# A change to a kernel

A Trainium2 kernel in raw Bass. Each change is traced through the code before it is run; then its result is given, and at the end why.

## The inputs

From the reference program:

~~~python
kernel_name = 'mk_adaln_d1_jaxref_r8_6d238c'
~~~

The reference program's inputs, by name, type and shape:

~~~text
L0_attn_x: float32 [1, 2048, 128]
L0_attn_Wq: float32 [128, 128]
L0_attn_bq: float32 [128]
L0_attn_Wk: float32 [128, 128]
L0_attn_bk: float32 [128]
L0_attn_Wv: float32 [128, 128]
L0_attn_bv: float32 [128]
L0_ffn_Wqkv: float32 [6, 128, 3072]
L0_ffn_q_scale: float32 [6, 64]
L0_ffn_k_scale: float32 [6, 64]
L0_ffn_Wo: float32 [6, 1024, 128]
L0_ffn_ln_g: float32 [6, 128]
L0_ffn_ln_b: float32 [6, 128]
L0_ffn_W1: float32 [6, 128, 682]
L0_ffn_b1: float32 [6, 682]
L0_ffn_W2: float32 [6, 341, 128]
L0_ffn_b2: float32 [6, 128]
L0_c: float32 [1, 128]
L0_wmod: float32 [128, 768]
~~~

## The kernel

This version passes the check below. Parts that the changes do not touch are left out, as marked.

~~~python
from contextlib import ExitStack
import numpy as np
import concourse.bass as bass
from concourse import mybir
F32 = mybir.dt.float32
BF16 = mybir.dt.bfloat16
I32 = mybir.dt.int32
ALU = mybir.AluOpType
ACT = mybir.ActivationFunctionType
AX = mybir.AxisListType
P = 128
T = 2048
NT = T // P
L = 6
H = 16
DH = 64
W = 32
NW = P // W
PR = H // 2
NK = 2 * W
FI = 341
FCH = [(0, 128), (128, 128), (256, 85)]
E = L * NT
BANK = 512
BIG = 1.0e30
MAGIC = 0x5F3759DF
LN_EPS = 1e-5
NORM_EPS2 = 1e-24
FILL, UNROLL = 6, 2
LAST = E + 5
STAGE = 4
def shape_tables():
# ... lines 33 to 41 left out
    carry = np.tile(base ** (P / (W // 2)), P // len(base))[:, None]
# ... lines 43 to 54 left out
def program(nc, x, wq, bq, wk, bk, wv, bv, wqkv, qs, ks, wo, lng, lnb, w1, b1, w2, b2, c, wmod,
            eye, tab, maskt, diagt, carryt, out):
    SCALE = float(P) ** -0.5
    ctx = ExitStack()
    with ctx:
        def sb(name, *shape, dt=F32):
            return ctx.enter_context(nc.sbuf_tensor(name, [P, *shape], dt))
        def sem(name):
            return ctx.enter_context(nc.semaphore(name))
        ident = sb("ident", P)
        diag = sb("diag", P)
        maskb = sb("maskb", NT * NK, dt=BF16)
        identb = sb("identb", P, dt=BF16)
        tabb = sb("tabb", NT * 4 * DH)
        wqk = sb("wqk", 2 * 2048)
        w1b = sb("w1b", 2 * 2 * FI)
        b1b = sb("b1b", 2 * 2 * FI)
        w2b = sb("w2b", 2 * 3 * P)
        scl = sb("scl", 2 * 4 * DH)
        wvo = sb("wvo", L * H * P)
        PAD = W + 1
# ... lines 76 to 82 left out
        def cols(n):
            at[0] += n
            return small[:, at[0] - n:at[0]]
# ... lines 86 to 94 left out
        ri_, carry = cols(16), cols(1)
# ... lines 96 to 98 left out
        smax, rsum, dummy = cols(16), cols(16), cols(2)
# ... lines 100 to 111 left out
        def buf(n):
            off[0] += n
            return arena[:, off[0] - n:off[0]]
# ... lines 115 to 120 left out
        QT, KT = buf(1024), buf(PR * (P + W))
        sm, pr, pT = buf(1024), buf(1024), buf(1024)
        ysb = [buf(1024), buf(1024)]
        osb, xs2, xn2, xnT, x2c = buf(P), buf(P), buf(P), buf(P), buf(P)
        gate, gel, ha, hh = (vtok[:, FI * i:FI * i + FI] for i in range(4))
        hT_, fsb = vtok[:, 4 * FI:4 * FI + 3 * P], vtok[:, 4 * FI + 3 * P:4 * FI + 4 * P]
        QT3 = QT.rearrange("p (a t) -> p a t", a=PR)
        KT3 = KT.rearrange("p (a t) -> p a t", a=PR)
        pT3 = pT.rearrange("p (a t) -> p a t", a=PR)
        ps = ctx.enter_context(nc.psum_tensor("ps", [P, 8 * BANK], F32))
        pj = ps[:, 0:1024]
        tp = ps[:, 1024:2048]
        sy = ps[:, 2048:3072]
        b6 = ps[:, 3072:3584]
        b7 = ps[:, 3584:4096]
        s_x, s_cw, s_wl, s_small = sem("s_x"), sem("s_cw"), sem("s_wl"), sem("s_small")
        s_id, s_wqk, s_w1, s_b1, s_w2 = sem("s_id"), sem("s_wqk"), sem("s_w1"), sem("s_b1"), sem("s_w2")
        s_scl, s_tab, s_msk, s_lnp = sem("s_scl"), sem("s_tab"), sem("s_msk"), sem("s_lnp")
        s_wst = [sem("s_wst%d" % i) for i in range(STAGE)]
        s_out = sem("s_out")
        v_ch = sem("v_ch")
        a_sig, v_silu, t_mod, v_mod = sem("a_sig"), sem("v_silu"), sem("t_mod"), sem("v_mod")
        v_xn, t_xT, t_xnT, a_x1, a_hT = sem("v_xn"), sem("t_xT"), sem("t_xnT"), sem("a_x1"), sem("a_hT")
        t_q, t_k, t_v, a_qk, v_v = sem("t_q"), sem("t_k"), sem("t_v"), sem("a_qk"), sem("v_v")
        t_wvT, a_wvT, t_m, a_m = sem("t_wvT"), sem("a_wvT"), sem("t_m"), sem("a_m")
        t_s, v_nm, a_e = sem("t_s"), sem("v_nm"), sem("a_e")
        t_mr, v_mrow, t_mc, v_mcol, a_gs, v_z, t_z, v_vs = (sem("t_mr"), sem("v_mrow"), sem("t_mc"), sem("v_mcol"),
                                                    sem("a_gs"), sem("v_z"), sem("t_z"), sem("v_vs"))
        t_av, v_x1, t_x1t, v_xn2, t_x2T, a_xa = (sem("t_av"), sem("v_x1"), sem("t_x1t"), sem("v_xn2"),
                                                 sem("t_x2T"), sem("a_xa"))
        g_init, a_bf = sem("g_init"), sem("a_bf")
        v_fin, t_fin, a_fin = sem("v_fin"), sem("t_fin"), sem("a_fin")
        names = ("g_h g_tab g_qr g_kr g_krn g_sq g_pn g_kcar "
                 "t_tq t_tk t_xw t_pq t_pk t_sc t_pT t_y0 t_y1 t_o t_to t_x2 t_xnt t_hg t_ha t_th t_w2 t_tf "
                 "a_sqq a_sqk a_QT a_KT a_ex a_pT a_y0 a_y1 a_gel a_xs a_xd a_xs2 a_xw a_os a_f a_hd a_xnT "
                 "v_xb v_qq v_xa v_ssq v_mx v_sub v_bn v_kk v_ssk v_gate v_ha v_rs v_lnx v_sum v_ri")
        S = {n: sem("p" + n) for n in names.split()}
        block = ctx.enter_context(nc.Block())
        def need(eng, name, e):
            if isinstance(e, int):
                e = min(e, E - 1)
                if e + ahead.get(name, 0) < 0:
                    return
            eng.wait_ge(S[name], e + (ahead.get(name, 0) + 1))
        ahead = {"v_xa": NT}
        def apart(eng):
            eng.wait_ge(s_id, 16)
        def live(e):
            return not isinstance(e, int) or 0 <= e < E
        def run(eng, step, end=E):
            for n in range(FILL):
                step(n, n % 2)
            with eng.Fori(FILL, end, UNROLL) as i:
                for u in range(UNROLL):
                    step(i + u, u)
            for n in range(end, LAST):
                step(n, n % 2)
        def tile_of(e):
            return e % NT
        def layer_of(e):
            return e // NT
        def slot_of(e):
            return (e // NT) % 2
        @block.sync
        def _(sp):
            sp.dma_start(xtok, x[0].rearrange("(t p) d -> p t d", p=P)).then_inc(s_x, 16)
            sp.dma_start(ident[:, :], eye).then_inc(s_id, 16)
            sp.dma_start(ccol, c).then_inc(s_cw, 16)
            sp.dma_start(wmod_s, wmod).then_inc(s_cw, 16)
            sp.dma_start(wq_s, wq).then_inc(s_wl, 16)
            sp.dma_start(wk_s, wk).then_inc(s_wl, 16)
            sp.dma_start(wv_s, wv).then_inc(s_wl, 16)
            sp.dma_start(bqc, bq.rearrange("(d a) -> d a", a=1)).then_inc(s_wl, 16)
            sp.dma_start(bkc, bk.rearrange("(d a) -> d a", a=1)).then_inc(s_wl, 16)
            sp.dma_start(bvr, bv.partition_broadcast(P)).then_inc(s_wl, 16)
            sp.dma_start(diag[:, :], diagt).then_inc(s_wl, 16)
            for l in range(L):
                if l >= STAGE:
                    sp.wait_ge(t_m, 2 * (l - STAGE + 1))
                sp.dma_start(wv_st[l % STAGE], wqkv[l, :, 2048:3072]).then_inc(s_wst[l % STAGE], 16)
                sp.dma_start(wo_st[l % STAGE].rearrange("p (a d) -> p a d", a=PR),
                             wo[l].rearrange("(a p) d -> p a d", p=P)).then_inc(s_wst[l % STAGE], 16)
            sp.dma_start(tabb[:, :], tab).then_inc(s_tab, 16)
            sp.dma_start(carry, carryt).then_inc(s_lnp, 16)
            sp.dma_start(lngT, lng).then_inc(s_lnp, 16)
            sp.dma_start(lnbT, lnb).then_inc(s_lnp, 16)
            sp.dma_start(b2T, b2).then_inc(s_lnp, 16)
            def layer_weights(l):
                o = (l % 2)
                def dst(t, n):
                    return t[:, bass.ds(o * n, n)]
                sp.dma_start(dst(wqk, 2048), wqkv[l, :, 0:2048]).then_inc(s_wqk, 16)
                sp.dma_start(dst(w1b, 2 * FI), w1[l]).then_inc(s_w1, 16)
                sp.dma_start(dst(b1b, 2 * FI), b1[l].partition_broadcast(P)).then_inc(s_b1, 16)
                w2d = dst(w2b, 3 * P)
                for j, (k0, kn) in enumerate(FCH):
                    sp.dma_start(w2d[0:kn, j * P:(j + 1) * P], w2[l, k0:k0 + kn, :]).then_inc(s_w2, 16)
                for j, (r, lo) in enumerate(((qs, 0), (qs, 1), (ks, 0), (ks, 1))):
                    sd = dst(scl, 4 * DH)
                    if lo == 0:
                        sp.dma_start(sd[:, j * DH:(j + 1) * DH], r[l].partition_broadcast(P)).then_inc(s_scl, 16)
                    else:
                        for a in range(2):
                            sp.dma_start(sd[:, j * DH + 32 * a:j * DH + 32 * a + 32],
                                         r[l, 32 - 32 * a:64 - 32 * a].partition_broadcast(P)).then_inc(s_scl, 16)
            layer_weights(0)
            sp.wait_ge(t_s, NT)
            for s_, v_ in ((s_wqk, 16), (s_w1, 16), (s_b1, 16), (s_w2, 48), (s_scl, 96)):
                sp.wait_ge(s_, v_)
            layer_weights(1)
            sp.wait_ge(t_av, 4)
            sp.dma_start(sm, maskt).then_inc(s_msk, 16)
            with sp.Fori(2, L) as l:
                through = sp.snap(l * NT - (NT - 1))
                apart(sp)
                sp.wait_ge(S["t_w2"], through)
                layer_weights(l)
            for i in range(4):
# ... lines 239 to 243 left out
        def _(pe):
            mm = nc.tensor.matmul
            def tr(o, i, n=P):
                return nc.tensor.transpose(o, i, ident[0:n, 0:n])
            pe.wait_ge(s_cw, 32)
            pe.wait_ge(v_silu, 1)
            for j in range(6):
                last = mm(b7[:, j:j + 1], wmod_s[:, j * P:(j + 1) * P], silu, start=True, stop=True)
            last.then_inc(t_mod, 1)
            pe.wait_ge(s_x, 16)
            pe.wait_ge(s_id, 16)
            for t in range(NT):
                last = tr(ps[:, P * t:P * t + P], xtok[:, t, :])
# ... lines 257 to 259 left out
            for t in range(NT):
# ... lines 261 to 263 left out
                if t % 4 == 3:
                    last.then_inc(t_xnT, 1)
            pe.wait_ge(s_wl, 112)
            for j in range(4):
                pe.wait_ge(a_x1, j + 1)
                pe.wait_ge(a_hT, j + 1)
                mm(ps[:, 512 * j:512 * j + 512], wq_s, hT[:, 512 * j:512 * j + 512],
                   start=True, stop=True).then_inc(t_q, 1)
            for j in range(4):
                mm(ps[:, T + 512 * j:T + 512 * j + 512], wk_s, hT[:, 512 * j:512 * j + 512],
                   start=True, stop=True).then_inc(t_k, 1)
            for t in range(NT):
                if t % 4 == 0:
# ... lines 277 to 280 left out
            def wv_transposes(l):
                pe.wait_ge(s_wst[l % STAGE], 32 * (l // STAGE + 1))
                if l >= 2:
                    pe.wait_ge(a_wvT, l - 1)
                for p in range(PR):
                    last = tr(ps[:, 1024 * (l % 2) + P * p:1024 * (l % 2) + P * p + P],
                              wv_st[l % STAGE][:, P * p:P * p + P])
                last.then_inc(t_wvT, 1)
# ... lines 289 to 313 left out
            pe.wait_ge(v_mrow, 1)
            tr(ps[0:1, 0:P], mcol).then_inc(t_mr, 1)
            pe.wait_ge(v_mrow, 2)
            mm(ps[:, 512:513], ones[0:1, :], mrow[0:1, 0:1], start=True, stop=True).then_inc(t_mc, 1)
            pe.wait_ge(v_z, 1)
            mm(ps[:, 1024:1025], ones, zc, start=True, stop=True).then_inc(t_z, 1)
            pe.wait_ge(v_vs, 1)
            def to_tokens(j):
                pe.wait_ge(v_x1, j + 1)
                for t in range(4 * j, 4 * j + 4):
                    last = tr(ps[:, T + P * t:T + P * t + P], x1[:, P * t:P * t + P])
                last.then_inc(t_x1t, 1)
            def to_channels(j):
                pe.wait_ge(v_xn2, 4 * j + 4)
                for t in range(4 * j, 4 * j + 4):
                    last = tr(ps[:, P * t:P * t + P], xntok[:, t, :])
                last.then_inc(t_x2T, 1)
            for j in range(4):
                for s in range(4 * j + 4):
# ... lines 333 to 336 left out
                    if j and s == 3:
                        to_tokens(j - 1)
                last.then_inc(t_av, 1)
            to_tokens(3)
            for j in range(4):
                to_channels(j)
            def project(n, u, part, j):
                return mm(pj[:, 512 * j:512 * j + 512], xs[u][:, W:],
                          wqk[:, bass.ds(slot_of(n) * 2048 + (1024 * part + 512 * j), 512)],
                          start=True, stop=True)
            def masks(e):
                m = maskb[:, bass.ds(tile_of(e) * NK, NK)][:, None, :].broadcast_to([P, PR, NK])
                for r in range(2):
                    mm(sy[:, 512 * r:512 * r + 512].rearrange("p (a k) -> p a k", k=NK), identb[:, :], m,
                       start=True, stop=False)
            def scores(pairs):
                for p in pairs:
                    for j in range(NW):
                        for r in range(2):
                            last = mm(sy[W * j:W * j + W, 512 * r + NK * p:512 * r + NK * p + NK],
                                      QT3[DH * r:DH * r + DH, p, W * j:W * j + W],
                                      KT3[DH * r:DH * r + DH, p, W * j:W * j + NK],
                                      start=False, stop=(p == PR - 1))
                return last
            def values(u, r, o):
                for j in range(NW):
                    last = mm(o[:, 256 * j:256 * j + 256].rearrange("p (a q) -> p a q", a=PR),
                              xw[u][DH * r:DH * r + DH, P * j:P * j + P],
                              pT3[DH * r:DH * r + DH, :, W * j:W * j + W], start=True, stop=True)
                return last
            def output(e, r):
                for p in range(PR):
                    last = mm(b7[:, 0:P], ysb[r][:, P * p:P * p + P],
                              wvo[:, bass.ds(layer_of(e) * (H * P) + (r * PR + p) * P, P)],
                              start=(r == 1 and p == 0), stop=(r == 0 and p == PR - 1))
                return last
            def step(n, u):
# ... lines 374 to 389 left out
                if live(n - 5):
                    need(pe, "a_hd", n - 5)
                    pe.wait_ge(s_w2, (layer_of(n - 5) + 1) * 48)
                    for j, (k0, kn) in enumerate(FCH):
                        last = mm(b6[:, 384:512], hT_[0:kn, P * j:P * j + P],
                                  w2b[0:kn, bass.ds(slot_of(n - 5) * 3 * P + P * j, P)],
                                  start=(j == 0), stop=(j == 2))
                    last.then_inc(S["t_w2"], 1)
                if live(n - 1):
                    need(pe, "a_y0", n - 3)
                    masks(n - 1)
                if live(n - 1):
                    apart(pe)
                    need(pe, "a_KT", n - 1)
                    need(pe, "g_kcar", n - 1)
                    scores(range(0, 4))
                if live(n - 5):
                    need(pe, "a_f", n - 5)
                    tr(b6[:, 0:P], fsb).then_inc(S["t_tf"], 1)
                if live(n - 3):
                    need(pe, "a_os", n - 3)
                    tr(b7[:, 0:P], osb).then_inc(S["t_to"], 1)
                if live(n):
                    need(pe, "a_sqq", n)
# ... lines 414 to 418 left out
                if live(n - 4):
                    need(pe, "v_lnx", n - 4)
                    need(pe, "v_xb", n - 3)
                    tr(b7[:, P:2 * P], xn2).then_inc(S["t_xnt"], 1)
                if live(n - 1):
                    scores(range(5, 6))
# ... lines 425 to 430 left out
                if live(n - 1):
                    scores(range(6, 8)).then_inc(S["t_sc"], 1)
                if live(n - 4):
                    need(pe, "a_xnT", n - 4)
                    need(pe, "v_xa", n - 5)
                    pe.wait_ge(s_w1, (layer_of(n - 4) + 1) * 16)
                    mm(b6[:, 0:FI], xnT, w1b[:, bass.ds(slot_of(n - 4) * 2 * FI + FI, FI)],
                       start=True, stop=True).then_inc(S["t_hg"], 1)
                if live(n - 3):
                    need(pe, "a_xs2", n - 3)
                    need(pe, "a_xnT", n - 4)
                    tr(b7[:, 2 * P:3 * P], xs2).then_inc(S["t_x2"], 1)
                if live(n - 2):
                    need(pe, "a_pT", n - 2)
                    need(pe, "a_xw", n - 2)
                    values(u, 1, tp).then_inc(S["t_y1"], 1)
                if live(n - 4):
                    need(pe, "v_gate", n - 4)
                    mm(b6[:, 0:FI], xnT, w1b[:, bass.ds(slot_of(n - 4) * 2 * FI, FI)],
                       start=True, stop=True).then_inc(S["t_ha"], 1)
                if live(n - 1):
                    need(pe, "a_xd", n - 1)
                    need(pe, "v_bn", n - 3)
                    need(pe, "a_xnT", n - 4)
                    for j in range(NW):
                        last = tr(b7[:, P * j:P * j + P], xd[:, P * j:P * j + P])
                    last.then_inc(S["t_xw"], 1)
                if live(n - 2):
                    need(pe, "v_sub", n - 1)
                    values(u, 0, sy).then_inc(S["t_y0"], 1)
                if live(n - 4):
                    need(pe, "g_h", n - 4)
                    need(pe, "v_ha", n - 4)
                    for j, (k0, kn) in enumerate(FCH):
                        last = tr(b6[0:kn, P * j:P * j + P], hh[:, k0:k0 + kn])
                    last.then_inc(S["t_th"], 1)
                if live(n):
                    need(pe, "g_qr", n)
                    need(pe, "a_y1", n - 2)
                    for p in range(PR):
                        last = tr(tp[:, P * p:P * p + P], qc[:, P * p:P * p + P])
                    last.then_inc(S["t_tq"], 1)
                if live(n - 2):
                    need(pe, "a_xw", n - 1)
                    need(pe, "a_y1", n - 2)
                    output(n - 2, 1)
            pe.wait_ge(a_xa, 4)
            pe.wait_ge(g_init, 3)
            pe.wait_ge(a_bf, 1)
            run(pe, step)
            for i in range(4):
                pe.wait_ge(v_fin, i + 1)
                for t in range(4 * i, 4 * i + 4):
                    last = tr(ps[:, P * t:P * t + P], x1[:, P * t:P * t + P])
                last.then_inc(t_fin, 1)
        @block.scalar
        def _(act):
            A = nc.scalar.activation
            def heads_first(ap):
                return ap.rearrange("d (a j q) -> d j a q", j=NW, a=PR)
            def by_window(ap):
                return ap.rearrange("d (j a q) -> d j a q", j=NW, a=PR)
            act.wait_ge(s_cw, 32)
            A(sig, ccol, ACT.Exp, scale=-1.0).then_inc(a_sig, 1)
            for j in range(4):
                act.wait_ge(t_xT, j + 1)
                A(x1[:, 512 * j:512 * j + 512], ps[:, 512 * j:512 * j + 512], ACT.Copy).then_inc(a_x1, 1)
            act.wait_ge(v_mod, 1)
            for j in range(4):
                act.wait_ge(t_xnT, j + 1)
                A(hT[:, 512 * j:512 * j + 512], ps[:, T + 512 * j:T + 512 * j + 512], ACT.Identity,
                  scale=ca1, bias=modT[:, 0:1]).then_inc(a_hT, 1)
            act.wait_ge(s_wl, 112)
            for j in range(4):
                act.wait_ge(t_q, j + 1)
# ... lines 506 to 511 left out
            act.wait_ge(t_wvT, 1)
            A(wvT[0], ps[:, 0:1024], ACT.Copy).then_inc(a_wvT, 1)
            for l in range(L):
                if l + 1 < L:
# ... lines 516 to 518 left out
                    k = (l + 1) % 2
                    A(wvT[k], ps[:, 1024 * k:1024 * k + 1024], ACT.Copy).then_inc(a_wvT, 1)
                for r in range(2):
                    act.wait_ge(t_m, 2 * l + r + 1)
                    A(wvo[:, (2 * l + r) * PR * P:(2 * l + r + 1) * PR * P], ps[:, T + 1024 * r:T + 1024 * r + 1024],
                      ACT.Copy).then_inc(a_m, 1)
            act.wait_ge(v_v, 4)
            for s in range(NT):
                act.wait_ge(v_nm, s + 1)
                base = T * (s % 2)
                A(arena[:, eoff[s]:eoff[s + 1]], ps[:, base + P * s:base + T], ACT.Exp,
                  scale=SCALE, bias=negm[:, s:s + 1], accum_out=esum[:, s:s + 1]).then_inc(a_e, 1)
            act.wait_ge(v_mcol, 1)
            A(gs, mx, ACT.Exp, scale=SCALE, bias=mcol).then_inc(a_gs, 1)
            act.wait_ge(g_init, 3)
            for j in range(4):
                act.wait_ge(t_x2T, j + 1)
                A(xa[:, PAD + 512 * j:PAD + 512 * j + 512], ps[:, 512 * j:512 * j + 512], ACT.Identity,
                  scale=cb1, bias=modT[:, 3:4]).then_inc(a_xa, 1)
            def shifted_input(e, u):
                need(act, "v_xa", e - NT)
                need(act, "a_xd", e - 2)
                need(act, "t_pk", e - 2)
                o = tile_of(e) * P + (PAD - W)
                A(xs[u][0:64, :], xa[0:64, bass.ds(o, P + W)], ACT.Copy)
                A(xs[u][64:128, :], xa[64:128, bass.ds(o - 1, P + W)], ACT.Copy).then_inc(S["a_xs"], 1)
            def step(n, u):
                if live(n - 3):
                    need(act, "t_o", n - 3)
                    need(act, "t_to", n - 4)
                    A(osb, b7[:, 0:P], ACT.Copy).then_inc(S["a_os"], 1)
                if live(n - 1):
                    need(act, "t_tk", n - 1)
                    need(act, "g_kcar", n - 1)
                    A(KT3[:, :, W:], tp.rearrange("p (a t) -> p a t", a=PR), ACT.Copy).then_inc(S["a_KT"], 1)
                if live(n - 5):
                    need(act, "t_w2", n - 5)
                    need(act, "t_tf", n - 6)
                    A(fsb, b6[:, 384:512], ACT.Copy).then_inc(S["a_f"], 1)
                if live(n + 1):
                    shifted_input(n + 1, 1 - u)
                if live(n):
                    need(act, "v_qq", n)
                    need(act, "v_ssq", n - 1)
                    A(sqq, pj, ACT.Square).then_inc(S["a_sqq"], 1)
                if live(n - 4):
                    A(dummy[:, 0:1], ones[:, 0:1], ACT.Gelu)
                if live(n - 3):
# ... lines 567 to 569 left out
                    A(xs2[0:64, :], xb[0:64, bass.ds(t3 * P + 1, P)], ACT.Copy)
                    A(xs2[64:128, :], xb[64:128, bass.ds(t3 * P, P)], ACT.Copy).then_inc(S["a_xs2"], 1)
                if live(n - 4):
                    need(act, "t_xnt", n - 4)
                    need(act, "t_ha", n - 5)
                    l4 = layer_of(n - 4)
                    A(xnT, b7[:, P:2 * P], ACT.Identity, scale=lngT[:, bass.ds(l4, 1)],
                      bias=lnbT[:, bass.ds(l4, 1)]).then_inc(S["a_xnT"], 1)
                if live(n - 2):
                    need(act, "t_pT", n - 2)
                    need(act, "t_y0", n - 3)
                    A(pT, tp, ACT.Copy).then_inc(S["a_pT"], 1)
                if live(n):
                    need(act, "v_kk", n)
                    need(act, "v_ssk", n - 1)
                    A(sqk, pj, ACT.Square).then_inc(S["a_sqk"], 1)
                if live(n - 4):
                    need(act, "v_gate", n - 4)
                    need(act, "g_h", n - 5)
                    A(gel, gate, ACT.Gelu).then_inc(S["a_gel"], 1)
                if live(n - 2):
                    need(act, "t_y1", n - 2)
                    need(act, "t_o", n - 3)
                    A(heads_first(ysb[1]), by_window(tp), ACT.Copy).then_inc(S["a_y1"], 1)
                if live(n - 1):
                    need(act, "t_xw", n - 1)
                    need(act, "t_y0", n - 3)
                    A(xw[1 - u], b7, ACT.Copy).then_inc(S["a_xw"], 1)
                if live(n):
                    need(act, "a_xs", n)
                    need(act, "t_xw", n - 1)
                    v = xs[u]
                    keys = bass.AP(v.tensor, v.offset, [v.ap[0], (W, NW), (0, 2), (1, NK)])
                    A(xd.rearrange("p (j r k) -> p j r k", j=NW, r=2), keys, ACT.Copy).then_inc(S["a_xd"], 1)
                if live(n - 1):
                    A(dummy[:, 1:2], ones[:, 0:1], ACT.Exp)
                if live(n - 2):
                    need(act, "t_y0", n - 2)
                    A(heads_first(ysb[0]), by_window(sy), ACT.Copy).then_inc(S["a_y0"], 1)
                if live(n - 4):
                    need(act, "t_th", n - 4)
                    need(act, "t_w2", n - 5)
                    A(hT_[:, 0:2 * P], b6[:, 0:2 * P], ACT.Copy)
                    A(hT_[0:85, 2 * P:3 * P], b6[0:85, 2 * P:3 * P], ACT.Copy).then_inc(S["a_hd"], 1)
                if live(n):
                    need(act, "t_tq", n)
                    need(act, "t_sc", n - 1)
                    A(QT, tp, ACT.Copy).then_inc(S["a_QT"], 1)
                if live(n - 1):
                    need(act, "g_sq", n - 1)
                    need(act, "t_pT", n - 2)
                    A(pr, sm, ACT.Exp).then_inc(S["a_ex"], 1)
            act.wait_ge(s_msk, 16)
            act.wait_ge(s_id, 16)
            A(maskb[:, :], sm, ACT.Copy)
            A(identb[:, :], ident[:, :], ACT.Copy).then_inc(a_bf, 1)
            act.wait_ge(s_lnp, 64)
            act.wait_ge(g_init, 3)
            shifted_input(0, 0)
            run(act, step, E - UNROLL)
            for i in range(4):
                act.wait_ge(t_fin, i + 1)
                A(arena[:, 2048 + 512 * i:2560 + 512 * i], ps[:, 512 * i:512 * i + 512], ACT.Copy).then_inc(a_fin, 1)
        @block.vector
        def _(dve):
            V = nc.vector
# ... lines 636 to 651 left out
            def link(ins):
                chained[0] += 1
                ins.then_inc(v_ch, 1)
                dve.wait_ge(v_ch, chained[0])
# ... lines 656 to 659 left out
            link(V.memset(ones, 1.0))
            dve.wait_ge(s_x, 16)
            def layer_stats(src, tiles):
                a, b = tiles[0], tiles[-1] + 1
                for t in tiles:
                    last = V.bn_stats(bnst[:, 6 * t:6 * t + 6], src(t))
                link(last)
                for t in tiles:
                    last = V.bn_aggr(bnmv[:, 2 * t:2 * t + 2], bnst[:, 6 * t:6 * t + 6])
                link(last)
                var = bnmv.rearrange("p (t k) -> p t k", k=2)[:, a:b, 1]
                link(V.tensor_scalar(nw_x[:, 0:b - a], var, LN_EPS, None, ALU.add))
                for r in rsqrt(b - a, nw_x[:, 0:b - a], rs16[:, a:b], link):
                    link(r)
            layer_stats(lambda t: xtok[:, t, :], range(NT))
            for t in range(NT):
                V.tensor_scalar(xntok[:, t, :], xtok[:, t, :], bnmv[:, 2 * t:2 * t + 1], rs16[:, t:t + 1],
                                ALU.subtract, ALU.mult).then_inc(v_xn, 1)
            dve.wait_ge(t_mod, 1)
            link(V.tensor_copy(modT, b7[:, 0:6]))
# ... lines 680 to 687 left out
            V.scalar_tensor_tensor(out=gbf, in0=tmpb[:, 1:2], scalar=-1.0, in1=tmpa[:, 1:2],
                                   op0=ALU.add, op1=ALU.mult).then_inc(v_mod, 1)
            dve.wait_ge(s_wl, 112)
            for j in range(4):
# ... lines 692 to 727 left out
            CH = 14
            start = chained[0]
            def heads(ap):
                return ap.rearrange("p (h w d) -> p h w d", h=H, w=2)
            def rot(ap):
                return heads(ap)[:, :, ::-1, :]
            def table(u, k):
                return tabs[u][:, DH * k:DH * k + DH].rearrange("p (w d) -> p w d", w=2)[:, None, :, :]\
                    .broadcast_to([P, H, 2, DH // 2])
            def step(n, u):
                count = [0]
                def linked():
                    dve.wait_ge(v_ch, n * CH + (start + count[0]))
                def link_on(times=1):
                    for _ in range(times):
                        if count[0] > 0:
                            linked()
                        chain[count[0]]().then_inc(v_ch, 1)
                        count[0] += 1
# ... lines 747 to 766 left out
                if live(n - 2):
                    need(dve, "a_ex", n - 2)
                    need(dve, "g_pn", n - 3)
                    V.tensor_reduce(rsum, pr.rearrange("p (h k) -> p h k", h=H), AX.X, ALU.add)\
                        .then_inc(S["v_sum"], 1)
                    need(dve, "v_sum", n - 2)
                    V.reciprocal(ri_, rsum).then_inc(S["v_ri"], 1)
                if live(n):
                    need(dve, "t_pq", n)
# ... lines 776 to 778 left out
                if live(n):
                    V.tensor_tensor(heads(qsn), rot(pj), table(u, 1), ALU.mult).then_inc(S["v_qq"], 1)
                if live(n - 5):
                    need(dve, "t_tf", n - 5)
                    need(dve, "a_xs", n - 4)
                    t5 = tile_of(n - 5)
                    V.scalar_tensor_tensor(out=xa[:, bass.ds(t5 * P + PAD, P)], in0=b6[:, 0:P],
                                           scalar=b2T[:, bass.ds(layer_of(n - 5), 1)],
                                           in1=xb[:, bass.ds(t5 * P + 1, P)], op0=ALU.add, op1=ALU.add)\
                        .then_inc(S["v_xa"], 1)
                if live(n - 3):
                    need(dve, "t_to", n - 3)
                    t3 = tile_of(n - 3)
                    V.tensor_tensor(xb[:, bass.ds(t3 * P + 1, P)], b7[:, 0:P], xa[:, bass.ds(t3 * P + PAD, P)],
                                    ALU.add).then_inc(S["v_xb"], 1)
                if live(n):
                    need(dve, "a_sqq", n)
                    V.tensor_reduce(nw_x[:, 0:16], sqq.rearrange("p (h d) -> p h d", h=H), AX.X, ALU.add)\
                        .then_inc(S["v_ssq"], 1)
                if live(n):
                    need(dve, "t_pk", n)
                    need(dve, "t_tk", n - 1)
                    V.tensor_tensor(heads(kc), heads(pj), table(u, 2), ALU.mult)
                if live(n):
                    V.tensor_tensor(heads(ksn), rot(pj), table(u, 3), ALU.mult).then_inc(S["v_kk"], 1)
                if live(n - 1):
                    need(dve, "t_sc", n - 1)
                    V.tensor_reduce(smax.rearrange("p (a r) -> p r a", r=2),
                                    sy.rearrange("p (r a k) -> p r a k", r=2, k=NK), AX.X, ALU.max)\
                        .then_inc(S["v_mx"], 1)
                if live(n - 4):
                    need(dve, "t_hg", n - 4)
                    need(dve, "a_gel", n - 5)
                    dve.wait_ge(s_b1, (layer_of(n - 4) + 1) * 16)
                    V.tensor_tensor(gate, b6[:, 0:FI], b1b[:, bass.ds(slot_of(n - 4) * 2 * FI + FI, FI)],
                                    ALU.add).then_inc(S["v_gate"], 1)
                if live(n - 3):
                    need(dve, "t_x2", n - 3)
                    V.tensor_copy(x2c, b7[:, 2 * P:3 * P])
                    V.bn_stats(st2, b7[:, 2 * P:3 * P]).then_inc(S["v_bn"], 1)
                if live(n - 1):
                    need(dve, "v_mx", n - 1)
                    need(dve, "a_ex", n - 2)
                    V.tensor_tensor(sm.rearrange("p (a r k) -> p r a k", r=2, k=NK),
                                    sy.rearrange("p (r a k) -> p r a k", r=2, k=NK),
                                    smax.rearrange("p (a r) -> p r a", r=2)[:, :, :, None]
                                    .broadcast_to([P, 2, PR, NK]), ALU.subtract).then_inc(S["v_sub"], 1)
                if live(n - 4):
                    need(dve, "t_ha", n - 4)
                    need(dve, "g_h", n - 5)
                    V.tensor_tensor(ha, b6[:, 0:FI], b1b[:, bass.ds(slot_of(n - 4) * 2 * FI, FI)],
                                    ALU.add).then_inc(S["v_ha"], 1)
                if live(n):
                    need(dve, "a_sqk", n)
                    V.tensor_reduce(nw_x[:, 16:32], sqk.rearrange("p (h d) -> p h d", h=H), AX.X, ALU.add)\
                        .then_inc(S["v_ssk"], 1)
                if chained_step:
                    apart(dve)
# ... lines 837 to 842 left out
                if live(n):
                    need(dve, "g_sq", n - 2)
                    V.tensor_scalar(q8[u], rk[u][:, 0:16], 8.0, None, ALU.mult).then_inc(S["v_rs"], 1)
                if live(n - 3):
                    need(dve, "t_xnt", n - 4)
                    V.tensor_scalar(xn2, x2c, mv2[:, 0:1], rk[u][:, 32:33], ALU.subtract, ALU.mult)\
                        .then_inc(S["v_lnx"], 1)
            dve.wait_ge(s_lnp, 64)
            dve.wait_ge(a_bf, 1)
            dve.wait_ge(a_xa, 4)
            V.memset(mv2, 0.0).then_inc(S["v_xa"], NT)
            run(dve, step)
            need(dve, "v_xa", E - 1)
            for i in range(4):
                d = x1[:, 512 * i:512 * i + 512]
                V.scalar_tensor_tensor(out=d, in0=xa[:, PAD + 512 * i:PAD + 512 * i + 512], scalar=gbf, in1=d,
                                       op0=ALU.mult, op1=ALU.add).then_inc(v_fin, 1)
        @block.gpsimd
        def _(pool):
            G = nc.gpsimd
            pool.wait_ge(t_av, 4)
            G.memset(xa[:, 0:PAD], 0.0).then_inc(g_init, 1)
            G.memset(xb[:, 0:1], 0.0).then_inc(g_init, 1)
            G.memset(KT, 0.0).then_inc(g_init, 1)
            def scaled_tables(e, u):
                need(pool, "v_kk", e - 2)
                pool.wait_ge(s_scl, (layer_of(e) + 1) * 96)
                G.tensor_tensor(tabs[u], tabb[:, bass.ds(tile_of(e) * 4 * DH, 4 * DH)],
                                scl[:, bass.ds(slot_of(e) * 4 * DH, 4 * DH)], ALU.mult).then_inc(S["g_tab"], 1)
            def step(n, u):
                if live(n - 2):
                    need(pool, "v_ri", n - 2)
                    p3 = pr.rearrange("p (h k) -> p h k", h=H)
                    G.tensor_tensor(p3, p3, ri_[:, :, None].broadcast_to([P, H, NK]), ALU.mult)\
                        .then_inc(S["g_pn"], 1)
                if live(n + 1):
                    scaled_tables(n + 1, 1 - u)
                if live(n):
                    need(pool, "v_qq", n)
                    G.tensor_tensor(qc, qc, qsn, ALU.add).then_inc(S["g_qr"], 1)
                if live(n):
                    need(pool, "v_kk", n)
                    G.tensor_tensor(kc, kc, ksn, ALU.add).then_inc(S["g_kr"], 1)
                if live(n - 4):
                    need(pool, "v_ha", n - 4)
                    need(pool, "a_gel", n - 4)
                    need(pool, "t_th", n - 5)
                    G.tensor_tensor(hh, ha, gel, ALU.mult).then_inc(S["g_h"], 1)
                if live(n - 1):
                    need(pool, "v_sub", n - 1)
                    need(pool, "v_rs", n - 1)
                    s3 = sm.rearrange("p (h k) -> p h k", h=H)
                    G.tensor_tensor(s3, s3, q8[1 - u][:, :, None].broadcast_to([P, H, NK]), ALU.mult)\
                        .then_inc(S["g_sq"], 1)
                if live(n):
                    need(pool, "t_sc", n - 1)
                    need(pool, "a_KT", n - 1)
                    G.tensor_tensor(KT3[:, :, 0:W], KT3[:, :, P:P + W],
                                    carry[:, :, None].broadcast_to([P, PR, W]), ALU.mult)\
                        .then_inc(S["g_kcar"], 1)
                if live(n):
                    need(pool, "v_rs", n)
                    need(pool, "g_kr", n)
                    k3 = kc.rearrange("p (h d) -> p h d", h=H)
                    G.tensor_tensor(k3, k3, rk[u][:, 16:32][:, :, None].broadcast_to([P, H, DH]), ALU.mult)\
                        .then_inc(S["g_krn"], 1)
            pool.wait_ge(a_xa, 4)
            pool.wait_ge(s_tab, 16)
            pool.wait_ge(s_lnp, 64)
            pool.wait_ge(g_init, 3)
            scaled_tables(0, 0)
            run(pool, step, E - UNROLL)
_INS = ["L0_attn_x", "L0_attn_Wq", "L0_attn_bq", "L0_attn_Wk", "L0_attn_bk", "L0_attn_Wv", "L0_attn_bv",
        "L0_ffn_Wqkv", "L0_ffn_q_scale", "L0_ffn_k_scale", "L0_ffn_Wo", "L0_ffn_ln_g", "L0_ffn_ln_b",
        "L0_ffn_W1", "L0_ffn_b1", "L0_ffn_W2", "L0_ffn_b2", "L0_c", "L0_wmod"]
def kernel(**inputs):
# ... lines 919 to 925 left out
    aps = [nc.dram_tensor(n, a.shape, mybir.dt.from_np(a.dtype), kind="ExternalInput").ap()
           for n, a in arrays.items()]
    out = nc.dram_tensor("out", (1, T, P), F32, kind="ExternalOutput").ap()
# ... lines 929 to 932 left out
~~~

## The check

Each version is built for the chip and then run in the instruction-level simulator with its race detector on. The run must end, and the outputs must be finite and agree with the reference within bounds. A version can fail by a data race, a semaphore race, a deadlock, NaN or inf, wrong values, a read of memory that it has not written, or a refusal by the build. The simulator fills memory that was never written with NaN and refuses most reads of bytes that still belong to an earlier tile.

## Change 1, to the kernel above

~~~diff
--- before.py
+++ after.py
@@ -3,7 +3,6 @@
 import concourse.bass as bass
 from concourse import mybir
 F32 = mybir.dt.float32
-BF16 = mybir.dt.bfloat16
 I32 = mybir.dt.int32
 ALU = mybir.AluOpType
 ACT = mybir.ActivationFunctionType
@@ -63,8 +62,7 @@
             return ctx.enter_context(nc.semaphore(name))
         ident = sb("ident", P)
         diag = sb("diag", P)
-        maskb = sb("maskb", NT * NK, dt=BF16)
-        identb = sb("identb", P, dt=BF16)
+        maskb = sb("maskb", NT * NK)
         tabb = sb("tabb", NT * 4 * DH)
         wqk = sb("wqk", 2 * 2048)
         w1b = sb("w1b", 2 * 2 * FI)
@@ -133,7 +131,7 @@
         sy = ps[:, 2048:3072]
         b6 = ps[:, 3072:3584]
         b7 = ps[:, 3584:4096]
-        s_x, s_cw, s_wl, s_small = sem("s_x"), sem("s_cw"), sem("s_wl"), sem("s_small")
+        s_x, s_cw, s_wl = sem("s_x"), sem("s_cw"), sem("s_wl")
         s_id, s_wqk, s_w1, s_b1, s_w2 = sem("s_id"), sem("s_wqk"), sem("s_w1"), sem("s_b1"), sem("s_w2")
         s_scl, s_tab, s_msk, s_lnp = sem("s_scl"), sem("s_tab"), sem("s_msk"), sem("s_lnp")
         s_wst = [sem("s_wst%d" % i) for i in range(STAGE)]
@@ -148,12 +146,12 @@
                                                     sem("a_gs"), sem("v_z"), sem("t_z"), sem("v_vs"))
         t_av, v_x1, t_x1t, v_xn2, t_x2T, a_xa = (sem("t_av"), sem("v_x1"), sem("t_x1t"), sem("v_xn2"),
                                                  sem("t_x2T"), sem("a_xa"))
-        g_init, a_bf = sem("g_init"), sem("a_bf")
+        g_init = sem("g_init")
         v_fin, t_fin, a_fin = sem("v_fin"), sem("t_fin"), sem("a_fin")
-        names = ("g_h g_tab g_qr g_kr g_krn g_sq g_pn g_kcar "
+        names = ("g_h g_tab g_qr g_kr g_krn g_sub g_sq g_pn "
                  "t_tq t_tk t_xw t_pq t_pk t_sc t_pT t_y0 t_y1 t_o t_to t_x2 t_xnt t_hg t_ha t_th t_w2 t_tf "
-                 "a_sqq a_sqk a_QT a_KT a_ex a_pT a_y0 a_y1 a_gel a_xs a_xd a_xs2 a_xw a_os a_f a_hd a_xnT "
-                 "v_xb v_qq v_xa v_ssq v_mx v_sub v_bn v_kk v_ssk v_gate v_ha v_rs v_lnx v_sum v_ri")
+                 "a_sqq a_sqk a_QT a_KT a_ex a_pT a_y0 a_y1 a_gel a_xs a_xd a_xs2 a_xw a_os a_f a_hd a_xnT a_kcar "
+                 "v_xb v_qq v_xa v_ssq v_ms v_mx v_bn v_kk v_ssk v_gate v_ha v_rs v_lnx v_sum v_ri")
         S = {n: sem("p" + n) for n in names.split()}
         block = ctx.enter_context(nc.Block())
         def need(eng, name, e):
@@ -200,6 +198,7 @@
                 sp.dma_start(wv_st[l % STAGE], wqkv[l, :, 2048:3072]).then_inc(s_wst[l % STAGE], 16)
                 sp.dma_start(wo_st[l % STAGE].rearrange("p (a d) -> p a d", a=PR),
                              wo[l].rearrange("(a p) d -> p a d", p=P)).then_inc(s_wst[l % STAGE], 16)
+            sp.dma_start(maskb[:, :], maskt).then_inc(s_msk, 16)
             sp.dma_start(tabb[:, :], tab).then_inc(s_tab, 16)
             sp.dma_start(carry, carryt).then_inc(s_lnp, 16)
             sp.dma_start(lngT, lng).then_inc(s_lnp, 16)
@@ -228,8 +227,6 @@
             for s_, v_ in ((s_wqk, 16), (s_w1, 16), (s_b1, 16), (s_w2, 48), (s_scl, 96)):
                 sp.wait_ge(s_, v_)
             layer_weights(1)
-            sp.wait_ge(t_av, 4)
-            sp.dma_start(sm, maskt).then_inc(s_msk, 16)
             with sp.Fori(2, L) as l:
                 through = sp.snap(l * NT - (NT - 1))
                 apart(sp)
@@ -344,19 +341,13 @@
                 return mm(pj[:, 512 * j:512 * j + 512], xs[u][:, W:],
                           wqk[:, bass.ds(slot_of(n) * 2048 + (1024 * part + 512 * j), 512)],
                           start=True, stop=True)
-            def masks(e):
-                m = maskb[:, bass.ds(tile_of(e) * NK, NK)][:, None, :].broadcast_to([P, PR, NK])
-                for r in range(2):
-                    mm(sy[:, 512 * r:512 * r + 512].rearrange("p (a k) -> p a k", k=NK), identb[:, :], m,
-                       start=True, stop=False)
             def scores(pairs):
                 for p in pairs:
                     for j in range(NW):
                         for r in range(2):
                             last = mm(sy[W * j:W * j + W, 512 * r + NK * p:512 * r + NK * p + NK],
                                       QT3[DH * r:DH * r + DH, p, W * j:W * j + W],
-                                      KT3[DH * r:DH * r + DH, p, W * j:W * j + NK],
-                                      start=False, stop=(p == PR - 1))
+                                      KT3[DH * r:DH * r + DH, p, W * j:W * j + NK], start=True, stop=True)
                 return last
             def values(u, r, o):
                 for j in range(NW):
@@ -396,12 +387,10 @@
                                   start=(j == 0), stop=(j == 2))
                     last.then_inc(S["t_w2"], 1)
                 if live(n - 1):
-                    need(pe, "a_y0", n - 3)
-                    masks(n - 1)
-                if live(n - 1):
                     apart(pe)
                     need(pe, "a_KT", n - 1)
-                    need(pe, "g_kcar", n - 1)
+                    need(pe, "a_kcar", n - 1)
+                    need(pe, "a_y0", n - 3)
                     scores(range(0, 4))
                 if live(n - 5):
                     need(pe, "a_f", n - 5)
@@ -456,14 +445,8 @@
                         last = tr(b7[:, P * j:P * j + P], xd[:, P * j:P * j + P])
                     last.then_inc(S["t_xw"], 1)
                 if live(n - 2):
-                    need(pe, "v_sub", n - 1)
+                    need(pe, "v_ms", n - 1)
                     values(u, 0, sy).then_inc(S["t_y0"], 1)
-                if live(n - 4):
-                    need(pe, "g_h", n - 4)
-                    need(pe, "v_ha", n - 4)
-                    for j, (k0, kn) in enumerate(FCH):
-                        last = tr(b6[0:kn, P * j:P * j + P], hh[:, k0:k0 + kn])
-                    last.then_inc(S["t_th"], 1)
                 if live(n):
                     need(pe, "g_qr", n)
                     need(pe, "a_y1", n - 2)
@@ -474,9 +457,14 @@
                     need(pe, "a_xw", n - 1)
                     need(pe, "a_y1", n - 2)
                     output(n - 2, 1)
+                if live(n - 4):
+                    need(pe, "g_h", n - 4)
+                    need(pe, "v_ha", n - 4)
+                    for j, (k0, kn) in enumerate(FCH):
+                        last = tr(b6[0:kn, P * j:P * j + P], hh[:, k0:k0 + kn])
+                    last.then_inc(S["t_th"], 1)
             pe.wait_ge(a_xa, 4)
             pe.wait_ge(g_init, 3)
-            pe.wait_ge(a_bf, 1)
             run(pe, step)
             for i in range(4):
                 pe.wait_ge(v_fin, i + 1)
@@ -549,7 +537,7 @@
                     A(osb, b7[:, 0:P], ACT.Copy).then_inc(S["a_os"], 1)
                 if live(n - 1):
                     need(act, "t_tk", n - 1)
-                    need(act, "g_kcar", n - 1)
+                    need(act, "a_kcar", n - 1)
                     A(KT3[:, :, W:], tp.rearrange("p (a t) -> p a t", a=PR), ACT.Copy).then_inc(S["a_KT"], 1)
                 if live(n - 5):
                     need(act, "t_w2", n - 5)
@@ -583,6 +571,10 @@
                     need(act, "v_kk", n)
                     need(act, "v_ssk", n - 1)
                     A(sqk, pj, ACT.Square).then_inc(S["a_sqk"], 1)
+                if live(n):
+                    need(act, "t_sc", n - 1)
+                    need(act, "a_KT", n - 1)
+                    A(KT3[:, :, 0:W], KT3[:, :, P:P + W], ACT.Copy, scale=carry).then_inc(S["a_kcar"], 1)
                 if live(n - 4):
                     need(act, "v_gate", n - 4)
                     need(act, "g_h", n - 5)
@@ -606,23 +598,19 @@
                 if live(n - 2):
                     need(act, "t_y0", n - 2)
                     A(heads_first(ysb[0]), by_window(sy), ACT.Copy).then_inc(S["a_y0"], 1)
+                if live(n):
+                    need(act, "t_tq", n)
+                    need(act, "t_sc", n - 1)
+                    A(QT, tp, ACT.Copy).then_inc(S["a_QT"], 1)
+                if live(n - 1):
+                    need(act, "g_sq", n - 1)
+                    need(act, "t_pT", n - 2)
+                    A(pr, sm, ACT.Exp).then_inc(S["a_ex"], 1)
                 if live(n - 4):
                     need(act, "t_th", n - 4)
                     need(act, "t_w2", n - 5)
                     A(hT_[:, 0:2 * P], b6[:, 0:2 * P], ACT.Copy)
                     A(hT_[0:85, 2 * P:3 * P], b6[0:85, 2 * P:3 * P], ACT.Copy).then_inc(S["a_hd"], 1)
-                if live(n):
-                    need(act, "t_tq", n)
-                    need(act, "t_sc", n - 1)
-                    A(QT, tp, ACT.Copy).then_inc(S["a_QT"], 1)
-                if live(n - 1):
-                    need(act, "g_sq", n - 1)
-                    need(act, "t_pT", n - 2)
-                    A(pr, sm, ACT.Exp).then_inc(S["a_ex"], 1)
-            act.wait_ge(s_msk, 16)
-            act.wait_ge(s_id, 16)
-            A(maskb[:, :], sm, ACT.Copy)
-            A(identb[:, :], ident[:, :], ACT.Copy).then_inc(a_bf, 1)
             act.wait_ge(s_lnp, 64)
             act.wait_ge(g_init, 3)
             shifted_input(0, 0)
@@ -803,9 +791,11 @@
                     V.tensor_tensor(heads(ksn), rot(pj), table(u, 3), ALU.mult).then_inc(S["v_kk"], 1)
                 if live(n - 1):
                     need(dve, "t_sc", n - 1)
-                    V.tensor_reduce(smax.rearrange("p (a r) -> p r a", r=2),
-                                    sy.rearrange("p (r a k) -> p r a k", r=2, k=NK), AX.X, ALU.max)\
-                        .then_inc(S["v_mx"], 1)
+                    need(dve, "a_ex", n - 2)
+                    V.tensor_tensor(sm.rearrange("p (a r k) -> p r a k", r=2, k=NK),
+                                    sy.rearrange("p (r a k) -> p r a k", r=2, k=NK),
+                                    maskb[:, bass.ds(tile_of(n - 1) * NK, NK)][:, None, None, :]
+                                    .broadcast_to([P, 2, PR, NK]), ALU.add).then_inc(S["v_ms"], 1)
                 if live(n - 4):
                     need(dve, "t_hg", n - 4)
                     need(dve, "a_gel", n - 5)
@@ -817,12 +807,10 @@
                     V.tensor_copy(x2c, b7[:, 2 * P:3 * P])
                     V.bn_stats(st2, b7[:, 2 * P:3 * P]).then_inc(S["v_bn"], 1)
                 if live(n - 1):
-                    need(dve, "v_mx", n - 1)
-                    need(dve, "a_ex", n - 2)
-                    V.tensor_tensor(sm.rearrange("p (a r k) -> p r a k", r=2, k=NK),
-                                    sy.rearrange("p (r a k) -> p r a k", r=2, k=NK),
-                                    smax.rearrange("p (a r) -> p r a", r=2)[:, :, :, None]
-                                    .broadcast_to([P, 2, PR, NK]), ALU.subtract).then_inc(S["v_sub"], 1)
+                    need(dve, "v_ms", n - 1)
+                    need(dve, "g_sub", n - 2)
+                    V.tensor_reduce(smax, sm.rearrange("p (h k) -> p h k", h=H), AX.X, ALU.max)\
+                        .then_inc(S["v_mx"], 1)
                 if live(n - 4):
                     need(dve, "t_ha", n - 4)
                     need(dve, "g_h", n - 5)
@@ -848,7 +836,7 @@
                     V.tensor_scalar(xn2, x2c, mv2[:, 0:1], rk[u][:, 32:33], ALU.subtract, ALU.mult)\
                         .then_inc(S["v_lnx"], 1)
             dve.wait_ge(s_lnp, 64)
-            dve.wait_ge(a_bf, 1)
+            dve.wait_ge(s_msk, 16)
             dve.wait_ge(a_xa, 4)
             V.memset(mv2, 0.0).then_inc(S["v_xa"], NT)
             run(dve, step)
@@ -883,23 +871,22 @@
                 if live(n):
                     need(pool, "v_kk", n)
                     G.tensor_tensor(kc, kc, ksn, ALU.add).then_inc(S["g_kr"], 1)
+                if live(n - 1):
+                    need(pool, "v_mx", n - 1)
+                    s3 = sm.rearrange("p (h k) -> p h k", h=H)
+                    G.tensor_tensor(s3, s3, smax[:, :, None].broadcast_to([P, H, NK]), ALU.subtract)\
+                        .then_inc(S["g_sub"], 1)
                 if live(n - 4):
                     need(pool, "v_ha", n - 4)
                     need(pool, "a_gel", n - 4)
                     need(pool, "t_th", n - 5)
                     G.tensor_tensor(hh, ha, gel, ALU.mult).then_inc(S["g_h"], 1)
                 if live(n - 1):
-                    need(pool, "v_sub", n - 1)
+                    need(pool, "g_sub", n - 1)
                     need(pool, "v_rs", n - 1)
                     s3 = sm.rearrange("p (h k) -> p h k", h=H)
                     G.tensor_tensor(s3, s3, q8[1 - u][:, :, None].broadcast_to([P, H, NK]), ALU.mult)\
                         .then_inc(S["g_sq"], 1)
-                if live(n):
-                    need(pool, "t_sc", n - 1)
-                    need(pool, "a_KT", n - 1)
-                    G.tensor_tensor(KT3[:, :, 0:W], KT3[:, :, P:P + W],
-                                    carry[:, :, None].broadcast_to([P, PR, W]), ALU.mult)\
-                        .then_inc(S["g_kcar"], 1)
                 if live(n):
                     need(pool, "v_rs", n)
                     need(pool, "g_kr", n)
~~~

### Trace

1. Hunks in order.
- `BF16` removed; `maskb` becomes fp32, `identb` removed.
- Semaphores `s_small`, `a_bf`, `g_kcar`, `v_sub` removed; `g_sub`, `a_kcar`, `v_ms` added.
- SP: mask DMA goes straight into `maskb` (`s_msk`); the DMA into `sm` and the `t_av` wait go.
- PE: `masks` removed; `scores` into `sy` (banks 4, 5) uses `start=True, stop=True`; waits `a_kcar`, `a_y0`, `v_ms`; the `t_th` block (`b6`) moves to the end; the `a_bf` wait goes.
- ACT: `a_KT` waits `a_kcar`; new carry copy on `KT3` with `scale=carry`; `a_hd` moves after `a_QT`, `a_ex`; the bf16 prologue goes.
- DVE: `sm = sy + maskb` (`v_ms`), max over `sm` into `smax` (`v_mx`); prologue waits `s_msk`.
- Pool: subtract on `sm` (`g_sub`); `g_sq` waits `g_sub`; carry block removed.

2. Names and space. The left-out lines (step, rsqrt, kernel, shape_tables) could name a removed object; every printed use is edited. `maskb` grows from 2048 to 4096 bytes per partition and `identb` frees 256, a net 1792 bytes. The total cannot be formed.

3. First read of `maskb`. The old DMA destination `sm` was 1024 fp32 columns; `maskb` is `NT * NK` = 1024 fp32, so no cast falls on the SP queue. DVE passes `dve.wait_ge(s_msk, 16)` before `run`, and only this DMA raises `s_msk`. At n=1 the slice is columns 0:64, at n=16 columns 960:1024, at n=96 (e=95, tile 15) again 960:1024.

4. Does `start=True` on every score matmul lose data? The Trainium skill, "PSUM — Partial Sum Buffer", states that the flag clears written-bits over bank × quadrant and leaves data in place. Each matmul contracts 64 rows once and writes its own 32 × 64 block; p=0..7, j=0..3, r=0,1 cover all of `sy`. Nothing accumulates, so cleared bits cost nothing. The `masks` block carried one wait, `a_y0` n-3, which now precedes `scores(range(0, 4))`. The r=0 row tile writes bank 4, r=1 bank 5, so row tiles never share a bank.

5. `sy` between DVE and PE. `v_ms(e)` waits `t_sc` e and is now the only DVE reader of `sy`. `values(u, 0, sy)` in step n waits `v_ms` n-1. At n=97 `need` clamps 96 to 95, a value of 96 that DVE reaches in step 96. Scores(e+1) wait `a_y0` e-1, which follows `t_y0` e-1, which follows `v_ms` e. For the first trip: scores(1) in PE step 2 precede `values(0)`, and `a_y0` -1 is skipped. Is `v_ms(0)` done before scores(1) overwrite `sy`? Scores(1) wait `a_KT` 1, after `t_tk` 1, after `g_krn(1)` in left-out lines. The printed route: `a_kcar` 1 itself waits only for `t_sc` 0 and `a_KT` 0. `a_KT(1)` needs `t_tk` 1, whose producer line is left out. The old DVE reads of `sy` sat at the same or a later position; `v_rs(1)` comes after `v_ms(0)` in DVE step 1, and `g_krn(1)` waits `need(pool, "v_rs", n)` before writing the `kc` that the key transposes read. That line closes it.

6. Chain on `sm`: `v_ms` → `v_mx` (waits `v_ms` n-1) → `g_sub` (waits `v_mx`) → `g_sq` (waits `g_sub`, `v_rs`) → `a_ex` (waits `g_sq`). The next `v_ms` waits `a_ex` n-2, covering every earlier access. `smax` is overwritten after `need(dve, "g_sub", n - 2)`. The head index in `sm` is a·2+r in both versions, and the new reduce indexes h directly, matching `q8`. Arithmetic stays (score + mask − max) · q8.

7. First write of `sm` in the arena, at n=1, where `a_ex` -1 is skipped. It follows `dve.wait_ge(a_xa, 4)` and `t_sc` 0, both later than the old `t_av` 4 gate, so prologue users of those bytes are finished.

8. Removed waits. `layer_weights(1)` still follows `t_s` and the five slot waits. The `Fori` body waits `t_w2`, which PE raises only after its `a_xa` wait, later than `t_av`. PE's `ident` reads are behind `pe.wait_ge(s_id, 16)`.

9. The carry copy on ACT. n=0: both waits skip; it reads `KT3[:, :, 128:160]`, zeroed under `g_init`, and ACT passes `act.wait_ge(g_init, 3)`; `carry` is under `act.wait_ge(s_lnp, 64)`. `carry` is a [128,1] column, a legal pointer scale by the Trainium skill, "ScalarE: Activation LUTs". n=5: it waits `t_sc` 4 (last reader of columns 0:32) and `a_KT` 4 (writer of 128:160). `a_KT(5)` in step 6 waits `a_kcar` 5 before overwriting 128:160, and so inherits `t_sc` 4. Source and destination columns are disjoint. n=95 is the last increment; scores(95) need 96 counts.

10. Does waiting on `t_sc` n-1 earlier in ACT's step close a cycle? In PE step n the printed ACT waits before `t_sc` are `a_hd` n-5, `a_KT`, `a_kcar` n-1, `a_y0` n-3, `a_f`, `a_os`, `a_sqq` n. All come from step n-1 or precede the carry copy in step n. Blocks at 414–418 and 425–430 are left out. `v_kk` n, needed just before by `a_sqk`, comes from `t_pk` n, which PE issues before `t_sc` or between; nothing ACT does after the copy is printed as a prerequisite.

11. Cycle through Pool. Pool step n: `g_qr`, `g_kr`, then `g_sub` needs `v_mx` n-1. On DVE, `v_mx` follows `v_ms`, `v_gate` (`t_hg`, `a_gel` n-5) and `v_bn` (`t_x2`). `t_hg` and `t_x2` need `a_xnT`, `a_xs2`, `v_xa`, all early in the step. None needs Pool step n beyond `g_pn`. `g_h` now comes after `g_sub` and needs `v_ha`, which needs `t_ha` (after `a_pT`, `v_gate`) and `g_h` n-5. `a_gel` n-4 follows the carry copy and needs `v_gate`. No loop.

12. Reordered tails. PE: `t_y0` (`v_ms`), `t_tq` (`g_qr`, `a_y1`), `output(n-2, 1)`, `t_th` (`g_h`). ACT: `a_y0`, `a_QT` (`t_tq`), `a_ex` (`g_sq`), `a_hd` (`t_th`). `g_sq` n-1 needs `v_rs` n-1 from the previous step. `a_hd` is raised at the end of step n and awaited in PE step n+1. Does anything in `b6` lose an order? `t_th` still waits `v_ha` n-4, the last DVE read of `b6[:, 0:FI]`; the next PE write to `b6` (`t_w2`) waits `a_hd`. ACT's `a_f` waits `t_w2`. Did `t_tq` rely on `g_h` by position? It writes `tp` behind `a_y1` n-2 and reads `qc` behind `g_qr`. `output(n-2, 1)` writes `b7` behind `a_xw` n-1, itself after `t_xw`, which waits `v_bn` and `a_xnT`. Each access keeps its own wait.

13. Semaphore counts. `v_ms`, `g_sub`, `a_kcar` each have one producer raising by 1 per element, 96 in all, so a wait value names one increment.

14. Weighing. No printed access loses its order, no cycle appears, and the arithmetic is unchanged. The riskiest new access is the carry copy into `KT3[:, :, 0:W]`, closed by `need(act, "t_sc", n - 1)` and `need(pe, "a_kcar", n - 1)`. Residual risk lies in the 1792 extra SBUF bytes and the left-out step lines. The version should pass.

Verdict before the run: it passes the check (chance of passing: 80 in 100).

### Result

The version failed with a data race.

~~~text
PsumBankConflict: PSUM bank conflict (core 0): PE WRITE(ps) and the earlier DVE READ(ps) both use PSUM bank 7, partitions 0-31, and nothing orders them: the earlier instruction is DVE instruction #3306 and engine PE is only synchronized with DVE instructions through #3304.
Prior Instruction I-4423 : DVE BNStats out=[dt.float32@small_set+781:[[1024, 128], [1, 6]]] in=[dt.float32@ps_set+3840:[[4096, 128], [1, 128]]]  update:S[pv_bn]++1
Current Instruction I-2312 :  PE Matmult wait:S[pa_y1]>=96 out=[dt.float32@ps_set+3584:[[4096, 128], [1, 128]]] in=[dt.float32@wvo_set+11264:[[12288, 128], [1, 128]], dt.float32@arena_set+14912:[[17408, 128], [1, 128]]] start_tensor_calc=True stop_tensor_calc=False tile_size=(128, 128) tile_position=(0, 0) 
~~~

## Trying a fix

The PE write is `output(95, 1)` in step n=97, at `pa_y1>=96`, into columns 0:128 of `b7`. The DVE read, #3306, is the `bn_stats` of element 94 on `b7[:, 2 * P:3 * P]` in DVE step 97. Two instructions earlier, #3304 is `v_gate` of 93, the last DVE work that PE had awaited. Up to n=96 the `t_xw` block's `v_bn` n-3 wait covers this read, but at n=97 `live(n - 1)` is false. Formerly `t_th` came first, and its wait on `v_ha` 93, later on DVE than `v_bn` 94, gave the order; the change moved `t_th` behind `output(n - 2, 1)`. Trace step 12 missed the dead block. The repair must order the output itself after `v_bn` n-3; that keeps the new block order. No other printed bank 7 write after the move lacks this order.

~~~diff
--- before.py
+++ after.py
@@ -457,4 +457,5 @@
                     need(pe, "a_xw", n - 1)
                     need(pe, "a_y1", n - 2)
+                    need(pe, "v_bn", n - 3)
                     output(n - 2, 1)
                 if live(n - 4):
~~~

At n=97 the new wait asks for 95 counts of `v_bn`, which DVE reaches through `t_x2` 94, issued by PE before the output, so no cycle arises. In earlier steps the count repeats the `t_xw` wait, and at n=2 it is skipped. SBUF is unchanged. The run got as far as the drain, so the steady steps look sound; what remains is a second conflict in the last steps, likely only through left-out lines. Chance of passing: 88 in 100.

The patched version passed the check.

The run confirms that the added `need(pe, "v_bn", n - 3)` removes the reported conflict and that no further fault shows in the simulator; the patched version was not run on a chip. It cures the fault. At n=97 it adds the missing order; in the steps where the `t_xw` block is live it repeats that block's wait. Nothing of the change is given up, and the new block order stays.

## Why change 1 failed

The deciding rule comes from the message and agrees with the Trainium skill, "PSUM — Partial Sum Buffer": two engines on one bank × quadrant collide even at disjoint columns. A chip would raise a collision error and could read wrong data if the two accesses overlapped in time (not run).

The trace in hindsight. Step 12 went wrong: "`output(n-2, 1)` writes `b7` behind `a_xw` n-1, itself after `t_xw`, which waits `v_bn` and `a_xnT`. Each access keeps its own wait." It assumed that the chain holds on every trip, yet at n=97 `e = min(e, E - 1)` reduces the `a_xw` wait to one that covers only `v_bn` 93. Step 5 worked that same clamp for `v_ms` at n=97, but step 12 ran no last trip. It asked whether `t_tq` leaned on `g_h` by position, then cleared `output` without noting what it had stood behind. Step 14's "No printed access loses its order" is therefore false, and the carry copy was not the riskiest place. The trace named no second fault, and the run of the patched version showed none.

To carry over. When a block with waits moves later in a software-pipelined step, list the accesses that used to stand behind its waits. Re-derive their order against other engines' accesses to the same bytes, or to the same PSUM bank and quadrant. Do so for the steady steps and also for the fill and drain steps, where `live` skips blocks and `need` skips a wait or clamps it to a count that may already be reached.
